# A change to a kernel

A Trainium2 kernel in raw Bass. Each change is traced through the code before it is run; then its result is given, and at the end why.

## The inputs

The reference program's inputs, by name, type and shape:

~~~text
L0_attn_x: float32 [8, 1024, 256]
L0_attn_Wa: float32 [256, 16]
L0_attn_ba: float32 [16]
L0_attn_We: float32 [256, 16]
L0_attn_be: float32 [16]
L0_attn_Wi: float32 [256, 256]
L0_attn_Wo: float32 [256, 256]
L0_attn_Wv: float32 [256, 256]
L0_attn_Wout: float32 [256, 256]
L0_attn_chi: float32 [16]
L0_attn_beta_p: float32 [16]
L0_attn_iv_p: float32 [16]
L0_attn_ov_p: float32 [16]
L0_ffn_wqkv: float32 [2, 256, 1536]
L0_ffn_q_scale: float32 [2, 64]
L0_ffn_k_scale: float32 [2, 64]
L0_ffn_wo: float32 [2, 512, 256]
L0_ffn_ln_g: float32 [2, 256]
L0_ffn_ln_b: float32 [2, 256]
L0_ffn_w1: float32 [2, 256, 1364]
L0_ffn_b1: float32 [2, 1364]
L0_ffn_w2: float32 [2, 682, 256]
L0_ffn_b2: float32 [2, 256]
L0_c: float32 [8, 256]
L0_wmod: float32 [256, 1536]
~~~

## The kernel

This version passes the check below. Parts that the changes do not touch are left out, as marked.

~~~python
from contextlib import ExitStack
import numpy as np
import concourse.bass as bass
from concourse import mybir
F32 = mybir.dt.float32
BF16 = mybir.dt.bfloat16
ALU = mybir.AluOpType
ACT = mybir.ActivationFunctionType
AX = mybir.AxisListType
P = 128
B, T, D = 8, 1024, 256
NT = T // P
DC = D // P
# ... lines 14 to 28 left out
NEXT = -(-(NU * MU - AHEAD) // 4)
CV_BANKS = (4, 5, 0, 1)
STATS = 4 * NT + 6
# ... lines 32 to 37 stand in the diff
FC = -(-HID // P)
FR = HID - (FC - 1) * P
LN_EPS = 1e-5
MASKED = -1e25
FREE = 1
SET_SILU, SET_ANGLE, SET_MOD, SET_ALL, ID_ALL = 3, 7, 23, 37, 7
def build(nc, x, Wa, ba, We, be, Wi, Wo, Wv, Wout, Wout_sw, head_vec, sgn, wqkv, q_scale, k_scale,
          wo, ln_g, ln_b, w1, b1, w2, b2, c, wmod, rope, mask, out):
    mod_d = nc.dram_tensor("mod_d", (B, 6 * D), F32, kind="Internal").ap()
    tab_d = nc.dram_tensor("tab_d", (NT, P, LAYERS * 4 * LD), F32, kind="Internal").ap()
    x1_d = nc.dram_tensor("x1_d", (B, T, D), F32, kind="Internal").ap()
    parts_d = nc.dram_tensor("parts_d", (2, PART, D, T), BF16, kind="Internal").ap()
    ctx = ExitStack()
    with ctx:
# ... lines 52 to 63 left out
        wqkv_sb = res("wqkv_sb", [P, LAYERS, DC, 3 * INNER])
        wo_sb = res("wo_sb", [P, LAYERS, INNER // P, D])
        w1_sb = res("w1_sb", [P, LAYERS, DC, 2 * HID])
        w2_sb = res("w2_sb", [P, LAYERS, FC, D])
        b1_sb = res("b1_sb", [P, LAYERS, 2, FC])
# ... lines 69 to 73 left out
        with ExitStack() as scope_a:
            tmp = nested(scope_a)
            modA = tmp("modA", [P, 3, D])
# ... lines 77 to 81 left out
            with ExitStack() as scope:
                tmp = nested(scope)
                wmod_sb = tmp("wmod_sb", [P, DC, 6 * D])
                cT = tmp("cT", [P, DC, B])
                ce = tmp("ce", [P, DC, B])
                modsb = tmp("modsb", [B, 6 * D])
                sg = tmp("sg", [B, 2, D])
# ... lines 89 to 94 left out
                scl = tmp("scl", [P, LAYERS, 4, LD])
                tabs = tmp("tabs", [P, NT, LAYERS, 4, LD])
# ... lines 97 to 111 left out
            den = tmp("den", [P, NT // NH, G])
        vt, cvT = hn, hT
        with ExitStack() as scope:
# ... lines 115 to 121 stand in the diff
                mask=tmp(f"mask_s{s}", [P, 2 * P]),
                x1n=tmp(f"x1n_s{s}", [P, 6]),
                uT=tmp(f"uT_s{s}", [P, LAYERS, 2 * P + 4]),
                big=tmp(f"big_s{s}", [P, LH, 2 * P]),
                pT=tmp(f"pT_s{s}", [P, LH, 2, P]),
                qz=tmp(f"qz_s{s}", [P, LH, P]),
                kT=tmp(f"kT_s{s}", [P, LAYERS, LH // 2, 2 * P]),
                v=tmp(f"v_s{s}", [P, LAYERS, 2, INNER]),
                oT=tmp(f"oT_s{s}", [P, INNER // P, P]),
                ush=tmp(f"ush_s{s}", [P, P]),
                crow=tmp(f"crow_s{s}", [1, LAYERS, P]),
# ... lines 133 to 145 left out
            ) | {"bk": 4 * s} for s in range(2)]
        psum = ctx.enter_context(nc.psum_tensor("psum", [P, 8, HALF], F32))
# ... lines 148 to 155 left out
        s_set_out = sem("s_set_out")
        s_x_in = sem("s_x_in")
        s_mod_in = sem("s_mod_in")
# ... lines 159 to 194 left out
        s_xs0_in = sem("s_xs0_in")
        s_xs_in = sem("s_xs_in")
        s_tab_in = sem("s_tab_in")
        s_zero = sem("s_zero")
        for s in range(2):
            S[s].update({"s_" + n: sem(f"s{s}_{n}") for n in (
                "mask_in ln0_ag ln0_rs ln0 uT_ps carry uT qkv sq vev ssum "
                "rn rope kn qkT_ps qz kT s_ps sm exp rz pn pT_ps pT o_ps oT kvprev "
                "wo_ps u1 sh_ps sh ub ln_ag ln_rs hl hl_ps hlT g_ps gelu act w2_ps u2 "
                "oo out").split()})
        X, Y = S
        def half(l, it, do, prev=True):
            before = (1 - l, it - 1 if l == 0 else it)
            for step in ("Xw2 Ys2 XuT Ys3 Xq01 Yp Xq2a Ywoa Ywob Xt Ysh Xq2b Xs0 Xs1 Xs2 Yh Xs3 Yw1a Yw1b "
                         "Xp | Yw2 Xwoa YuT Xwob Yq0a Xsh Yq0b Yq2a Xh Yq2b Xw1a Yt Xw1b Ys0 Ys1").split():
                if step == "|":
                    prev, before = True, (l, it)
                elif step[0] == "X":
# ... lines 213 to 218 stand in the diff
                tile(next(tiles))
            for q in range(AHEAD):
# ... lines 221 to 228 left out
        def _(sp):
# ... lines 230 to 235 left out
            def x_load(dst, b):
                return sp.dma_start(dst[:].unsqueeze(1), x.rearrange("b (t p) d -> p b t d", p=P)[:, bass.ds(b, 1)])
            x_load(hn, 0).then_inc(s_x_in, 16)
            with nc.allow_non_contiguous_dma("small set-up vectors"):
# ... lines 240 to 247 left out
                for l in range(LAYERS):
                    for n, v in ((0, q_scale), (1, k_scale)):
                        load(scl[:, l, n, :], v[l].partition_broadcast(P))
                        load(scl[:, l, 2 + n, 0:LD // 2], v[l, LD // 2:LD].partition_broadcast(P))
                        load(scl[:, l, 2 + n, LD // 2:LD], v[l, 0:LD // 2].partition_broadcast(P))
                load(wi_sb[:, 0], Wi.rearrange("(k p) n -> p k n", p=P))
                load(wi_sb[:, 1], Wo.rearrange("(k p) n -> p k n", p=P))
                load(wvea[:, :, 0:D], Wv.rearrange("(k p) n -> p k n", p=P))
                load(wvea[:, :, D:D + H], We.rearrange("(k p) n -> p k n", p=P))
# ... lines 257 to 265 stand in the diff
                sp.dma_start(tab_d.rearrange("t p (l n) -> l p t n", l=LAYERS)[l],
# ... lines 267 to 276 stand in the diff
                modulation(b)
                sp.wait_ge(s_vg, b * (2 * NG))
                sp.nop(nofuse=True)
                x_load(hn, b).then_inc(s_x_in, 16)
            def split_out(b):
# ... lines 282 to 287 left out
                for k in range(4):
                    sp.wait_ge(s_parts_out[k], FREE + b * 32 + 32)
                    sp.nop(nofuse=True)
            def stacks(b, g, prev=True):
# ... lines 292 to 297 left out
                for qk, order in ((0, PAIRS_Q), (1, PAIRS_K)):
                    for s, part in enumerate(order):
# ... lines 300 to 316 left out
            def x1_out(b):
                sp.wait_ge(s_x1, FREE + b * NT + NT)
                sp.nop(nofuse=True)
                sp.dma_start(x1_d.rearrange("b (t p) d -> p b t d", p=P)[:, bass.ds(b, 1)], xr[:].unsqueeze(1)).then_inc(s_x1_out, 16)
            def batch(b, more):
                for u in range(1, NU):
# ... lines 323 to 325 left out
                    if u == NU - 4 and more:
                        next_x(b + 1)
                if more:
                    split_out(b + 1)
                    stacks(b + 1, 0)
                    stacks(b + 1, 1)
                    maxima_in(b + 1, 0)
# ... lines 333 to 339 stand in the diff
                stacks(0, g, prev=False)
            maxima_in(0, 0)
            with nc.allow_non_contiguous_dma("small set-up vectors"):
                for l in range(LAYERS):
# ... lines 344 to 348 left out
                    for n in range(2):
                        o = n * HID
                        load_f(b1_sb[:, l, n, 0:FC - 1], b1[l, o:o + (FC - 1) * P].rearrange("(k p) -> p k", p=P))
                        load_f(b1_sb[0:FR, l, n, FC - 1:FC], b1[l, o + (FC - 1) * P:o + HID].unsqueeze(1))
                    load_f(b2_sb[:, l], b2[l].partition_broadcast(P))
                    load_f(lnv[:, l, 0], ln_g[l].rearrange("(k p) -> p k", p=P))
                    load_f(lnv[:, l, 1], ln_b[l].rearrange("(k p) -> p k", p=P))
            with sp.Fori(0, B - 1) as b:
                batch(b, True)
# ... lines 358 to 407 stand in the diff
        @block.tensor
        def _(pe):
# ... lines 410 to 412 left out
            for n in range(3):
                for k in range(DC):
                    mm = pe.matmul(psum[0:B, n, :], cT[:, k, :], wmod_sb[:, k, n * HALF:(n + 1) * HALF],
# ... lines 416 to 471 left out
            def st(b, e, pair):
                u, kc = e // NT, e % NT
                if kc == 0 and pair == 0:
                    pe.wait_ge(s_m_in[u % 2], FREE + b * (48 * NG) + 48 * (u // 2 + 1))
                if 2 * e + pair >= 2:
                    pe.wait_ge(s_exp, b * (NU * 16) + (2 * e + pair - 1))
# ... lines 478 to 504 left out
            def out_tile(b, t):
# ... lines 506 to 509 left out
                if t >= 2:
                    pe.wait_ge(s_x1, FREE + b * NT + t - 1)
# ... lines 512 to 515 left out
            def start(b, last=None):
                interleave(lambda q: score_job(b, q), lambda t: last is not None and out_tile(last, t),
                           lambda: maxima(b, 0))
                if last is not None:
                    pe.wait_ge(s_x1, FREE + last * NT + NT)
                st(b, 0, 0)
                st(b, 0, 1)
            def batch(b, more):
                for e in range(NU * NT):
                    u, kc = e // NT, e % NT
                    jobs = range(min(AHEAD + 4 * e, NU * MU), min(AHEAD + 4 * e + 4, NU * MU))
                    ahead = e - NEXT
# ... lines 528 to 575 left out
            def w2_block(w, l, n):
                bk = w["bk"]
                hid = w["pT"][:].rearrange("p h k n -> p (h k) n")
                pe.wait_ge(w["s_act"], n * FC + FC)
                for cc in range(FC):
                    rows = P if cc < FC - 1 else FR
                    mm = pe.matmul(psum[:, bk, 0:D], hid[0:rows, cc, :], w2_sb[0:rows, l, cc, :],
                                   start=(cc == 0), stop=(cc == FC - 1))
                mm.then_inc(w["s_w2_ps"], 1)
            def blk(name, w, l, it, prev=True):
                n, bk = it * 2 + l, w["bk"]
# ... lines 587 to 589 left out
                elif name == "uT":
                    src = w["u0"] if l == 0 else w["u"]
                    if l == 0:
                        pe.wait_ge(w["s_ln0"], it * 3 + 3)
# ... lines 594 to 610 left out
                elif name == "t":
                    qk = w["big"][:].rearrange("p h n -> p (h n)")
                    pe.wait_ge(w["s_kn"], n + 1)
# ... lines 614 to 645 left out
                elif name in ("woa", "wob"):
                    if name == "woa":
                        pe.wait_ge(w["s_oT"], n + 1)
                    half_k = INNER // P // 2
                    for k in range(half_k) if name == "woa" else range(half_k, 2 * half_k):
                        mm = pe.matmul(psum[:, bk + 1, 0:D], w["oT"][:, k, :], wo_sb[:, l, k, :],
                                       start=(k == 0), stop=(k == INNER // P - 1))
                    if name == "wob":
                        mm.then_inc(w["s_wo_ps"], 1)
                elif name == "sh":
                    pe.wait_ge(w["s_u1"], n + 1)
                    pe.matmul(psum[:, bk + 2, 0:P], turned[:], w["u"][:, P:D], start=True, stop=True) \
                        .then_inc(w["s_sh_ps"], 1)
                elif name == "h":
                    pe.wait_ge(w["s_hl"], n * 2 + 2)
                    for k in range(DC):
                        mm = pe.transpose(psum[:, bk, k * P:(k + 1) * P], w["hl"][:, k * P:(k + 1) * P], ident[:])
                    mm.then_inc(w["s_hl_ps"], 1)
                elif name in ("w1a", "w1b"):
                    if name == "w1a":
                        pe.wait_ge(w["s_hlT"], n * 2 + 2)
                    for m in range(2 * FC - 2) if name == "w1a" else range(2 * FC - 2, 2 * FC):
                        cc, rows = m % FC, P if m % FC < FC - 1 else FR
                        col = (HID if m < FC else 0) + cc * P
                        for k in range(DC):
                            mm = pe.matmul(psum[0:rows, bk + 1 + m // 4, (m % 4) * P:(m % 4 + 1) * P],
                                           w1_sb[:, l, k, col:col + rows], w["hlT"][:, k, :],
                                           start=(k == 0), stop=(k == DC - 1))
                        if m % 4 == 3:
# ... lines 675 to 694 stand in the diff
            act.activation(ce[:], cT[:], ACT.Exp, scale=-1.0).then_inc(s_set_act, 1)
            act.activation(he[:, 0:3], hv[:, 0:3], ACT.Exp, scale=-1.0).then_inc(s_set_act, 1)
# ... lines 697 to 712 left out
            def batch(b, more):
                for e in range(NU * NT):
                    for pair in range(2):
                        act.wait_ge(s_st_ps, b * (NU * 16) + (2 * e + pair + 1))
                        if e >= 2:
                            act.wait_ge(s_pv, b * (NU * NT) + (e - 1))
                        act.activation(pr[:, e % 2, 2 * pair:2 * pair + 2, :], psum[:, 2 * pair:2 * pair + 2, :],
# ... lines 720 to 723 left out
                if more:
# ... lines 725 to 736 left out
            def blk(name, w, l, it):
                n, bk = it * 2 + l, w["bk"]
# ... lines 739 to 743 left out
                elif name == "V":
                    act.wait_ge(w["s_qkv"], n * 2 + 2)
                    act.wait_ge(w["s_kvprev"], FREE + it * 4)
                    act.activation(w["v"][:, l, 1, :], psum[:, bk + 2, :], ACT.Copy).then_inc(w["s_vev"], 1)
# ... lines 748 to 754 left out
                elif name == "E":
                    for h in range(LH):
                        if h % 4 == 0:
                            act.wait_ge(w["s_sm"], n * 4 + (h // 4 * 2 + 2))
# ... lines 759 to 762 left out
                elif name == "C":
# ... lines 764 to 768 left out
                    act.activation(w["oT"][:].rearrange("p a n -> p (a n)"), psum[:, bk, :], ACT.Copy) \
                        .then_inc(w["s_oT"], 1)
                elif name == "H":
                    act.wait_ge(w["s_hl_ps"], n + 1)
                    for k in range(DC):
                        act.activation(w["hlT"][:, k, :], psum[:, bk, k * P:(k + 1) * P], ACT.Identity,
                                       scale=lnv[:, l, 0, k:k + 1], bias=lnv[:, l, 1, k:k + 1]).then_inc(w["s_hlT"], 1)
                elif name == "D":
                    gl = w["pT"][:].rearrange("p h k n -> p (h k) n")
                    for cc in range(FC):
# ... lines 779 to 781 left out
                        act.activation(gl[0:rows, cc, :], psum[0:rows, bk + 1 + cc // 4, (cc % 4) * P:(cc % 4 + 1) * P],
                                       ACT.Gelu, bias=b1_sb[0:rows, l, 1, cc:cc + 1]).then_inc(w["s_gelu"], 1)
            def turn(l, it, prev=True):
                before = (1 - l, it - 1 if l == 0 else it)
                if prev:
                    blk("E", Y, *before)
                blk("A", X, l, it)
                if prev:
                    blk("C", Y, *before)
                blk("B", X, l, it)
                blk("V", X, l, it)
                blk("E", X, l, it)
                if prev:
                    blk("D", Y, *before)
                blk("C", X, l, it)
                blk("A", Y, l, it)
                blk("H", X, l, it)
                blk("V", Y, l, it)
# ... lines 800 to 815 stand in the diff
            def link(ins):
                chain[0] += 1
# ... lines 818 to 835 left out
            link(dve.tensor_tensor(cT[:], cT[:], ce[:], ALU.mult))
# ... lines 837 to 840 left out
            link(dve.tensor_scalar(hc[:, 2], he[:, 0], float(np.pi), None, ALU.mult))
            link(dve.tensor_scalar(hc[:, 3], hc[:, 2], -1.0, float(np.pi / 2), ALU.mult, ALU.add))
            assert chain[0] == SET_ANGLE
            link(dve.tensor_tensor(hc[:, 0], he[:, 1], he[:, 2], ALU.mult))
            link(dve.tensor_tensor(hc[:, 0], hc[:, 0], he[:, 3], ALU.mult))
# ... lines 846 to 874 left out
            def split_block(b, n):
                c0, ps = b * (4 * BLOCKS), psum[:, 6 + n % 2, :]
                dve.wait_ge(s_proj, b * BLOCKS + n + 1)
                dve.wait_ge(s_parts_out[n % 4], FREE + b * 32 + 16 * (n // 4))
# ... lines 879 to 893 left out
            def gates(b):
# ... lines 895 to 898 left out
                dve.tensor_scalar(zt[:, :, H:NEA], zt[:, :, H:NEA], 1e-8, None, ALU.mult).then_inc(s_gate, 1)
            def maximum(b, q):
                u, m, kh = q // MU, (q % MU) // NH, q % NH
                dve.wait_ge(s_s_ps, b * (NU * MU) + (q + 1))
                dve.tensor_reduce(mx[:, u % 2, m, kh:kh + 1], psum[:, 6 + kh, :], AX.X, ALU.max).then_inc(s_max, 1)
# ... lines 904 to 917 left out
            def rows(b, u):
                dve.wait_ge(s_mT_ps, b * NU + u + 1)
                dve.wait_ge(s_m_in[u % 2], FREE + b * (48 * NG) + 48 * (u // 2))
                dve.tensor_copy(mrow[:, u % 2, :], bank_bf16(4 + u % 2)[0:PART * TU, 0:P]).then_inc(s_mrow, 1)
            def normalise(b, u):
# ... lines 923 to 928 left out
                dve.tensor_tensor(den[:], ov[:, :, :, DH + 1], zt[:, t0:t0 + nt, H + G * g:H + G * (g + 1)], ALU.mult).then_inc(s_den, 1)
# ... lines 930 to 948 left out
            def batch(b, more):
                for e in range(NU * NT):
# ... lines 951 to 961 left out
                    if more:
# ... lines 963 to 973 left out
                if more:
# ... lines 975 to 979 left out
                if more:
                    gates(b + 1)
                    start(b + 1, last=b)
# ... lines 983 to 985 left out
            dve.wait_ge(s_mod_in, 16)
            dve.wait_ge(s_ln1, LN1_ALL)
# ... lines 988 to 993 stand in the diff
                split_block(0, n)
            logits(0, False)
            gates(0)
            start(0)
            with dve.Fori(0, B - 1) as b:
                batch(b, True)
            batch(B - 1, False)
            def ln0(w, s, t, it):
                x1 = xs[:, s, bass.ds(t, 1), :].rearrange("p o d -> p (o d)")
                dve.bn_stats(w["x1n"][:], x1).then_inc(w["s_ln0_ag"], 1)
                dve.wait_ge(w["s_ln0_ag"], it * 2 + 1)
                dve.nop(nofuse=True)
                dve.bn_aggr(w["mv0"][:], w["x1n"][:]).then_inc(w["s_ln0_ag"], 1)
            def ln0_end(w, s, t, it):
                x1 = xs[:, s, bass.ds(t, 1), :].rearrange("p o d -> p (o d)")
                dve.wait_ge(w["s_ln0_rs"], it * 2 + 2)
                dve.tensor_scalar(w["u0"][:], x1, w["mv0"][:, 0:1], w["rs0"][:], ALU.subtract, ALU.mult).then_inc(w["s_ln0"], 1)
                dve.wait_ge(w["s_ln0"], it * 3 + 1)
                dve.tensor_tensor(w["u0"][:], w["u0"][:], modF[:, s, 1], ALU.mult).then_inc(w["s_ln0"], 1)
                dve.wait_ge(w["s_ln0"], it * 3 + 2)
                dve.tensor_tensor(w["u0"][:], w["u0"][:], modF[:, s, 0], ALU.add).then_inc(w["s_ln0"], 1)
            def finish_layer(w, l, n):
                dve.wait_ge(w["s_w2_ps"], n + 1)
                dve.wait_ge(w["s_ub"], n + 1)
                dve.tensor_tensor(w["u"][:], psum[:, w["bk"], 0:D], w["u"][:], ALU.add).then_inc(w["s_u2"], 1)
            def finish(w, s, t, it):
# ... lines 1020 to 1029 stand in the diff
                    if prev:
                        finish_layer(w, 1 - l, n - 1)
# ... lines 1032 to 1038 stand in the diff
                elif name == "A2":
                    sq = w["pT"][:].rearrange("p h k n -> p (h k n)")[:, 0:2 * INNER].rearrange("p (h d) -> p h d", d=LD)
                    qk = psum[:, bk:bk + 2, :].rearrange("p a (h d) -> p a h d", d=LD)
                    rot = flat[:, 0:2 * INNER].rearrange("p (a h d) -> p a h d", a=2, d=LD)
                    rs = flat[:, 2 * INNER:4 * INNER].rearrange("p (a h d) -> p a h d", a=2, d=LD)
                    dve.wait_ge(s_tab_in, it * 16 + 16)
                    dve.wait_ge(w["s_sq"], n + 1)
                    dve.tensor_reduce(w["ss"][:], sq, AX.X, ALU.add).then_inc(w["s_ssum"], 1)
                    dve.tensor_tensor(rot, qk, tab[:, l, 0:2].unsqueeze(2).broadcast_to([P, 2, LH, LD]), ALU.mult) \
                        .then_inc(w["s_rope"], 1)
                    hd = LD // 2
                    for lo, hi in ((0, hd), (hd, 0)):
                        ins = dve.tensor_tensor(rs[:, :, :, lo:lo + hd], qk[:, :, :, hi:hi + hd],
                                                tab[:, l, 2:4, lo:lo + hd].unsqueeze(2).broadcast_to([P, 2, LH, hd]), ALU.mult)
# ... lines 1053 to 1058 left out
                    dve.tensor_tensor(rot[:, 1], rot[:, 1], w["rn"][:, LH:2 * LH].unsqueeze(2).broadcast_to([P, LH, LD]), ALU.mult) \
                        .then_inc(w["s_kn"], 1)
                elif name == "B1":
                    dve.wait_ge(w["s_qkT_ps"], n * 2 + 2)
                    dve.wait_ge(w["s_kvprev"], FREE + it * 4)
                    dve.tensor_copy(w["kT"][:, l, :, P:2 * P], psum[:, bk + 1, :].rearrange("p (m q) -> p m q", q=P)) \
                        .then_inc(w["s_kT"], 1)
                elif name in ("B2", "B2a", "B2b", "B2c"):
                    if name == "B2":
                        dve.wait_ge(w["s_mask_in"], it * 16 + 16)
                        dve.wait_ge(w["s_rn"], n * 4 + 4)
                    for h in {"B2": range(0, 2), "B2a": range(2, 4), "B2b": range(4, 6), "B2c": range(6, 8)}[name]:
# ... lines 1071 to 1073 left out
                        ins = dve.tensor_tensor_reduce(out=w["big"][:, h, :],
                                                       in0=psum[:, bk + h // 2, (h % 2) * 2 * P:(h % 2 + 1) * 2 * P],
                                                       in1=w["mask"][:], scale=w["rn"][:, h:h + 1], scalar=-3.4e38,
                                                       op0=ALU.add, op1=ALU.max, accum_out=w["mx"][:, h:h + 1])
                    if name in ("B2a", "B2c"):
                        a = 0 if name == "B2a" else 4
                        ins.then_inc(w["s_sm"], 1)
                        dve.wait_ge(w["s_sm"], n * 4 + (a // 2 + 1))
                        dve.tensor_scalar(w["mx"][:, a:a + 4], w["mx"][:, a:a + 4], -1.0, None, ALU.mult).then_inc(w["s_sm"], 1)
                elif name == "B3":
                    for m in range(4):
# ... lines 1085 to 1087 left out
                        for h in (2 * m, 2 * m + 1):
                            ins = dve.tensor_scalar(w["big"][:, h, :], w["big"][:, h, :], w["rz"][:, h:h + 1], None, ALU.mult)
                        ins.then_inc(w["s_pn"], 1)
                elif name == "C1":
                    dve.wait_ge(w["s_wo_ps"], n + 1)
                    dve.tensor_tensor(w["u"][:], psum[:, bk + 1, 0:D], (w["u0"] if l == 0 else w["u"])[:], ALU.add) \
                        .then_inc(w["s_u1"], 1)
                elif name == "C2":
                    dve.wait_ge(w["s_u1"], n + 1)
                    dve.bn_stats(w["st"][:, 0, :], w["u"][:, 0:P]).then_inc(w["s_ln_ag"], 1)
                    dve.wait_ge(w["s_sh_ps"], n + 1)
                    dve.tensor_copy(w["ush"][:], psum[:, bk + 2, 0:P]).then_inc(w["s_sh"], 1)
# ... lines 1100 to 1106 stand in the diff
                    dve.bn_aggr(w["mv"][:], w["st"][:].rearrange("p a n -> p (a n)")).then_inc(w["s_ln_ag"], 1)
                elif name == "C3":
                    dve.wait_ge(w["s_ln_rs"], n * 2 + 2)
                    for k, src in ((0, w["u"][:, 0:P]), (1, w["ush"][:])):
                        dve.tensor_scalar(w["hl"][:, k * P:(k + 1) * P], src, w["mv"][:, 0:1], w["rs"][:], ALU.subtract, ALU.mult) \
                            .then_inc(w["s_hl"], 1)
                elif name == "D1":
                    dve.wait_ge(w["s_hl_ps"], n + 1)
                    for k in range(DC):
                        dve.tensor_scalar(w["hlT"][:, k, :], psum[:, bk, k * P:(k + 1) * P], lnv[:, l, 0, k:k + 1],
                                          lnv[:, l, 1, k:k + 1], ALU.mult, ALU.add).then_inc(w["s_hlT"], 1)
                elif name == "D2":
# ... lines 1119 to 1123 left out
                    for cc in range(FC):
                        rows, m = (P if cc < FC - 1 else FR), FC + cc
                        dve.scalar_tensor_tensor(out=gl[0:rows, cc, :],
                                                 in0=psum[0:rows, bk + 1 + m // 4, (m % 4) * P:(m % 4 + 1) * P],
# ... lines 1128 to 1203 stand in the diff
                gp.sem_inc(s, FREE)
            gp.memset(ident[:], 0.0).then_inc(s_id, 1)
            gp.wait_ge(s_id, 1)
# ... lines 1207 to 1213 left out
            for n, base in enumerate((1, 1 - P)):
# ... lines 1215 to 1221 left out
            def norm(b):
# ... lines 1223 to 1225 left out
                gp.tensor_scalar(rs1[:], mv1[:, :, 1], LN_EPS, 1.0, ALU.add, ALU.mult).then_inc(s_ln1, 1)
# ... lines 1227 to 1231 left out
                for t in range(NT):
                    gp.tensor_scalar(hn[:, t, :], hn[:, t, :], mv1[:, t, 0:1], rs1[:, t:t + 1], ALU.subtract, ALU.mult) \
# ... lines 1234 to 1236 left out
            gp.wait_ge(s_set_out, 16 * (1 + LAYERS))
# ... lines 1238 to 1248 left out
            def modulate(b):
                gp.wait_ge(s_mod_in, b * 16 + 16)
                gp.wait_ge(s_ln1, b * LN1_ALL + LN1_ALL)
                gp.nop(nofuse=True)
                gp.tensor_tensor(hn[:], hn[:], modA[:, 1].unsqueeze(1).broadcast_to([P, NT, D]), ALU.mult).then_inc(s_hn, 1)
                gp.wait_ge(s_hn, b * 2 + 1)
                gp.nop(nofuse=True)
                gp.tensor_tensor(hn[:], hn[:], modA[:, 0].unsqueeze(1).broadcast_to([P, NT, D]), ALU.add).then_inc(s_hn, 1)
            def values(b, g):
# ... lines 1258 to 1265 left out
                gp.tensor_tensor(vg[:, g % 2, :, :, 0:DH], vt[:, :, G * DH * g:G * DH * (g + 1)].rearrange("p t (h i) -> p t h i", i=DH),
                                 e.unsqueeze(3).broadcast_to([P, NT, G, DH]), ALU.mult).then_inc(s_vg, 1)
                gp.tensor_copy(vg[:, g % 2, :, :, DH], e).then_inc(s_vg, 1)
            def batch(b, more):
                values(b, 0)
                values(b, 1)
                gp.wait_ge(s_x1, FREE + b * NT)
                gp.nop(nofuse=True)
                gp.tensor_tensor(wga[:], wfold[:], modA[:, 2].unsqueeze(1).broadcast_to([P, DC, D]), ALU.mult).then_inc(s_wga, 1)
                values(b, 2)
                values(b, 3)
                if more:
                    norm(b + 1)
                    modulate(b + 1)
            with gp.Fori(0, B - 1) as b:
                batch(b, True)
            batch(B - 1, False)
            def ln0(w, it):
                gp.wait_ge(w["s_ln0_ag"], it * 2 + 2)
                gp.nop(nofuse=True)
                gp.tensor_scalar(w["rs0"][:], w["mv0"][:, 1:2], LN_EPS, 1.0, ALU.add, ALU.mult).then_inc(w["s_ln0_rs"], 1)
# ... lines 1287 to 1293 stand in the diff
                    gp.nop(nofuse=True)
                    gp.tensor_scalar(w["ss"][:], w["ss"][:], 1e-24, None, ALU.max).then_inc(w["s_rn"], 1)
                    for half_h in (slice(LH, 2 * LH), slice(0, LH)):
                        gp.wait_ge(w["s_rn"], n * 4 + 1)
                        gp.nop(nofuse=True)
                        gp.tensor_tensor(w["rn"][:, half_h], w["ss"][:, half_h], neghalf[:, 0:LH], ALU.pow).then_inc(w["s_rn"], 1)
                    gp.wait_ge(w["s_rn"], n * 4 + 3)
                    gp.nop(nofuse=True)
                    gp.tensor_scalar(w["rn"][:, 0:LH], w["rn"][:, 0:LH], 8.0, 1.0, ALU.mult, ALU.mult).then_inc(w["s_rn"], 1)
# ... lines 1303 to 1308 stand in the diff
                    gp.wait_ge(w["s_ln_ag"], n * 3 + 3)
                    gp.nop(nofuse=True)
                    gp.tensor_scalar(w["rs"][:], w["mv"][:, 1:2], LN_EPS, 1.0, ALU.add, ALU.mult).then_inc(w["s_ln_rs"], 1)
# ... lines 1312 to 1358 stand in the diff
    inv = (n(1.0) / n(10000.0) ** (half / n(LD))).astype(n)
    t = np.arange(T, dtype=n)
    fr = t[:, None] * inv[None, :]
    fr = np.concatenate([fr, fr], -1)
    base = (half + n(0.4 * LD)) / n(1.4 * LD)
# ... lines 1364 to 1371 left out
    mask = np.stack([keep & ((k >= 0) | (w > 0)) for w in range(NT)])
    return rope, np.where(mask, 0.0, MASKED).astype(n)
def kernel(**inputs):
# ... lines 1375 to 1377 left out
    rope, mask = _constants()
# ... lines 1379 to 1399 left out
~~~

## The check

Each version is built for the chip and then run in the instruction-level simulator with its race detector on. The run must end, and the outputs must be finite and agree with the reference within bounds. A version can fail by a data race, a semaphore race, a deadlock, NaN or inf, wrong values, a read of memory that it has not written, or a refusal by the build. The simulator fills memory that was never written with NaN and refuses most reads of bytes that still belong to an earlier tile.

## Change 1, to the kernel above

~~~diff
--- before.py
+++ after.py
@@ -32,6 +32,7 @@
 STACK_IN = 16 * 2 * len(PAIRS_Q)
 VW = 32
 NEA = 2 * H
+PAIRS = B // 2
 LAYERS, LH, LD = 2, 8, 64
 INNER = LH * LD
 HID = 682
@@ -115,7 +116,9 @@
             tmp = nested(scope)
             tab = tmp("tab", [P, LAYERS, 4, LD])
             xs = tmp("xs", [P, 2, NT, D])
-            modF = tmp("modF", [P, 2, 3, D])
+            modF = tmp("modF", [P, 2, 2, D])
+            zero = tmp("zero", [P, P])
+            gateF = tmp("gateF", [P, 2, D])
             S = [dict(
                 u0=tmp(f"u0_s{s}", [P, D]),
                 u=tmp(f"u_s{s}", [P, D]),
@@ -213,6 +216,18 @@
                     do(step[1:], X, l, it)
                 elif prev:
                     do(step[1:], Y, *before)
+        def windows(eng, step):
+            def pair(i, more):
+                with eng.Fori(1, NT - 1) as t:
+                    step(i, t, i * NT + t)
+                step(i, NT - 1, i * NT + (NT - 1))
+                if more:
+                    step(i + 1, 0, i * NT + NT)
+            with eng.Fori(0, PAIRS - 1) as i:
+                pair(i, True)
+            pair(PAIRS - 1, False)
+        def is_window(t, n):
+            return isinstance(t, int) and t == n
         def interleave(score, tile, rows, behind=0):
             tiles = iter(range(NT))
             for _ in range(5):
@@ -257,9 +272,16 @@
                 load(wvea[:, :, D + H:D + NEA], Wa.rearrange("(k p) n -> p k n", p=P))
                 load(bias_ea[:, 0:H], be.partition_broadcast(P))
                 load(bias_ea[:, H:NEA], ba.partition_broadcast(P))
+            md = mod_d.rearrange("b n -> (b n)")
+            def modulation(b):
+                sp.dma_start(modA[:].rearrange("p a d -> p (a d)"),
+                             md[bass.ds(b * (6 * D), 3 * D)].partition_broadcast(P)).then_inc(s_mod_in, 16)
             sp.wait_ge(s_set_dve, SET_MOD)
             sp.nop(nofuse=True)
             sp.dma_start(mod_d, modsb[:]).then_inc(s_set_out, 16)
+            sp.wait_ge(s_set_out, 16)
+            sp.nop(nofuse=True)
+            modulation(0)
             sp.wait_ge(s_set_dve, SET_ALL)
             sp.nop(nofuse=True)
             for l in range(LAYERS):
@@ -267,10 +289,6 @@
                              tabs[:, :, l].rearrange("p t a d -> p t (a d)")).then_inc(s_set_out, 16)
             sp.wait_ge(s_set_out, 16 * (1 + LAYERS))
             sp.nop(nofuse=True)
-            md = mod_d.rearrange("b n -> (b n)")
-            def modulation(b):
-                sp.dma_start(modA[:].rearrange("p a d -> p (a d)"),
-                             md[bass.ds(b * (6 * D), 3 * D)].partition_broadcast(P)).then_inc(s_mod_in, 16)
             def next_x(b):
                 sp.wait_ge(s_wga, b)
                 sp.nop(nofuse=True)
@@ -333,7 +351,6 @@
                 x1_out(b)
                 if more:
                     x_in(b + 1)
-            modulation(0)
             x_in(0, prev=False)
             split_out(0)
             for g in range(2):
@@ -358,50 +375,54 @@
             batch(B - 1, False)
             sp.wait_ge(s_x1_out, B * 16)
             sp.nop(nofuse=True)
-            with sp.Fori(0, B // 2) as i:
-                for w in S:
-                    sp.wait_ge(w["s_out"], FREE + i * (16 * NT))
+            def pair_in(i, last):
+                done, lo, hi = (s_xs_in, NT - 1, NT) if last else (s_xs0_in, 0, NT - 1)
+                for s in range(2):
+                    if last:
+                        sp.dma_start(gateF[:, s], md[bass.ds(i * (12 * D) + (6 * s + 5) * D, D)].partition_broadcast(P)) \
+                            .then_inc(done, 16)
+                    else:
+                        sp.dma_start(modF[:, s].rearrange("p a d -> p (a d)"),
+                                     md[bass.ds(i * (12 * D) + (6 * s + 3) * D, 2 * D)].partition_broadcast(P)).then_inc(done, 16)
+                    sp.dma_start(xs[:, s, lo:hi].unsqueeze(1),
+                                 x1_d.rearrange("b (t p) d -> p b t d", p=P)[:, bass.ds(i * 2 + s, 1), lo:hi]).then_inc(done, 16)
+            def tables(t, it, wait):
+                if wait:
+                    for w in S:
+                        sp.wait_ge(w["s_kn"], it * 2)
+                        sp.nop(nofuse=True)
+                sp.dma_start(tab[:].rearrange("p l a d -> p (l a d)"),
+                             tab_d[bass.ds(t, 1)].rearrange("o p n -> p (o n)")).then_inc(s_tab_in, 16)
+            def masks(w, t, it, wait):
+                if wait:
+                    sp.wait_ge(w["s_sm"], it * 8)
                     sp.nop(nofuse=True)
-                for s in range(2):
-                    sp.dma_start(modF[:, s].rearrange("p a d -> p (a d)"),
-                                 md[bass.ds(i * (12 * D) + (6 * s + 3) * D, 3 * D)].partition_broadcast(P)).then_inc(s_xs0_in, 16)
-                for lo, hi, done in ((0, 1, s_xs0_in), (1, NT, s_xs_in)):
-                    for s in range(2):
-                        sp.dma_start(xs[:, s, lo:hi].unsqueeze(1),
-                                     x1_d.rearrange("b (t p) d -> p b t d", p=P)[:, bass.ds(i * 2 + s, 1), lo:hi]).then_inc(done, 16)
-                sp.wait_ge(s_zero, i * 8 + 10)
+                sp.dma_start(w["mask"][:], mask[bass.ds(t, 1)].rearrange("o p n -> p (o n)")).then_inc(w["s_mask_in"], 16)
+            def store(w, s, i, t, it):
+                sp.wait_ge(w["s_oo"], it * 2 + 2)
                 sp.nop(nofuse=True)
-                def tables(t, it, wait):
-                    if wait:
-                        for w in S:
-                            sp.wait_ge(w["s_kn"], it * 2)
-                            sp.nop(nofuse=True)
-                    sp.dma_start(tab[:].rearrange("p l a d -> p (l a d)"),
-                                 tab_d[bass.ds(t, 1)].rearrange("o p n -> p (o n)")).then_inc(s_tab_in, 16)
-                def masks(w, t, it, wait):
-                    if wait:
-                        sp.wait_ge(w["s_sm"], it * 8)
+                sp.dma_start(out.rearrange("(i j) (t p) d -> i j t p d", j=2, p=P)[bass.ds(i, 1), s, bass.ds(t, 1)]
+                             .rearrange("o q p d -> p (o q d)"), w["o"][:]).then_inc(w["s_out"], 16)
+            def window(i, t, it, prev=True):
+                before = (i - 1, NT - 1) if is_window(t, 0) else (i, t - 1)
+                tables(t, it, prev)
+                for s, w in enumerate(S):
+                    masks(w, t, it, prev)
+                    if prev:
+                        store(w, s, *before, it - 1)
+                if is_window(t, NT - 1) and not isinstance(i, int):
+                    for w in S:
+                        sp.wait_ge(w["s_ln0"], it * 3 + 3)
                         sp.nop(nofuse=True)
-                    sp.dma_start(w["mask"][:], mask[bass.ds(t, 1)].rearrange("o p n -> p (o n)")).then_inc(w["s_mask_in"], 16)
-                def store(w, s, t, it):
-                    sp.wait_ge(w["s_oo"], it * 2 + 2)
-                    sp.nop(nofuse=True)
-                    sp.dma_start(out.rearrange("(i j) (t p) d -> i j t p d", j=2, p=P)[bass.ds(i, 1), s, bass.ds(t, 1)]
-                                 .rearrange("o q p d -> p (o q d)"), w["o"][:]).then_inc(w["s_out"], 16)
-                def window(t, it, prev):
-                    tables(t, it, prev)
-                    masks(X, t, it, prev)
-                    if prev:
-                        store(X, 0, t - 1, it - 1)
-                    masks(Y, t, it, prev)
-                    if prev:
-                        store(Y, 1, t - 1, it - 1)
-                window(0, i * NT, False)
-                with sp.Fori(1, NT) as t:
-                    window(t, i * NT + t, True)
-                last = i * NT + (NT - 1)
-                store(X, 0, NT - 1, last)
-                store(Y, 1, NT - 1, last)
+                    pair_in(i + 1, False)
+                if is_window(t, 0) and prev:
+                    pair_in(i, True)
+            pair_in(0, False)
+            pair_in(0, True)
+            window(0, 0, 0, prev=False)
+            windows(sp, window)
+            for s, w in enumerate(S):
+                store(w, s, PAIRS - 1, NT - 1, PAIRS * NT - 1)
             for w in S:
                 sp.wait_ge(w["s_out"], FREE + 16 * (B // 2) * NT)
                 sp.nop(nofuse=True)
@@ -675,20 +696,18 @@
                             mm.then_inc(w["s_g_ps"], 1)
                 else:
                     raise ValueError(name)
-            def first(name, w, l, it):
-                blk(name, w, l, it, prev=l == 1)
             pe.wait_ge(s_wf, 16 * loads[1])
-            with pe.Fori(0, B // 2) as i:
-                half(0, i * NT, first, prev=False)
-                half(1, i * NT, first)
-                with pe.Fori(1, NT) as t:
-                    for l in range(LAYERS):
-                        half(l, i * NT + t, blk)
-                last = i * NT + (NT - 1)
-                w2_block(X, 1, last * 2 + 1)
-                for name in ("s2", "s3", "p", "woa", "wob", "sh", "h", "w1a", "w1b"):
-                    blk(name, Y, 1, last)
-                w2_block(Y, 1, last * 2 + 1)
+            half(0, 0, lambda name, w, l, it: blk(name, w, l, it, prev=l == 1), prev=False)
+            half(1, 0, blk)
+            def window(i, t, it):
+                for l in range(LAYERS):
+                    half(l, it, blk)
+            windows(pe, window)
+            last = PAIRS * NT - 1
+            w2_block(X, 1, last * 2 + 1)
+            for name in ("s2", "s3", "p", "woa", "wob", "sh", "h", "w1a", "w1b"):
+                blk(name, Y, 1, last)
+            w2_block(Y, 1, last * 2 + 1)
         @block.scalar
         def _(act):
             act.wait_ge(s_wts, 16 * loads[0])
@@ -800,16 +819,15 @@
                 blk("D", X, l, it)
                 blk("B", Y, l, it)
             act.wait_ge(s_wf, 16 * loads[1])
-            with act.Fori(0, B // 2) as i:
-                act.wait_ge(s_zero, i * 8 + 10)
-                turn(0, i * NT, prev=False)
-                turn(1, i * NT)
-                with act.Fori(1, NT) as t:
-                    for l in range(LAYERS):
-                        turn(l, i * NT + t)
-                last = i * NT + (NT - 1)
-                for name in "ECD":
-                    blk(name, Y, 1, last)
+            act.wait_ge(s_zero, 9)
+            turn(0, 0, prev=False)
+            turn(1, 0)
+            def window(i, t, it):
+                for l in range(LAYERS):
+                    turn(l, it)
+            windows(act, window)
+            for name in "ECD":
+                blk(name, Y, 1, PAIRS * NT - 1)
         @block.vector
         def _(dve):
             chain = [0]
@@ -988,6 +1006,7 @@
             dve.tensor_tensor(hn[:], hn[:], modA[:, 1].unsqueeze(1).broadcast_to([P, NT, D]), ALU.mult).then_inc(s_hn, 1)
             dve.wait_ge(s_hn, 1)
             dve.tensor_tensor(hn[:], hn[:], modA[:, 0].unsqueeze(1).broadcast_to([P, NT, D]), ALU.add).then_inc(s_hn, 1)
+            dve.wait_ge(s_set_out, 16 * (1 + LAYERS))
             for c in range(4):
                 take_hT(0, c)
             for n in range(BLOCKS):
@@ -1020,10 +1039,10 @@
                 x1 = xs[:, s, bass.ds(t, 1), :].rearrange("p o d -> p (o d)")
                 dve.wait_ge(w["s_u2"], it * 2 + 2)
                 dve.wait_ge(w["s_out"], FREE + it * 16)
-                dve.tensor_tensor(w["o"][:], w["u"][:], modF[:, s, 2], ALU.mult).then_inc(w["s_oo"], 1)
+                dve.tensor_tensor(w["o"][:], w["u"][:], gateF[:, s], ALU.mult).then_inc(w["s_oo"], 1)
                 dve.wait_ge(w["s_oo"], it * 2 + 1)
                 dve.tensor_tensor(w["o"][:], w["o"][:], x1, ALU.add).then_inc(w["s_oo"], 1)
-            def blk(name, w, l, it, prev=True):
+            def blk(name, w, l, t, it, prev=True):
                 n, bk = it * 2 + l, w["bk"]
                 flat = w["big"][:].rearrange("p h n -> p (h n)")
                 if name == "F":
@@ -1032,7 +1051,8 @@
                 elif name == "U":
                     uT = w["uT"][:, l]
                     dve.wait_ge(w["s_uT_ps"], n + 1)
-                    dve.tensor_copy(uT[:, P + 1:P + 2], uT[:, 2 * P + 1:2 * P + 2]).then_inc(w["s_carry"], 1)
+                    dve.tensor_copy(uT[:, P + 1:P + 2], zero[:, 0:1] if is_window(t, 0) else uT[:, 2 * P + 1:2 * P + 2]) \
+                        .then_inc(w["s_carry"], 1)
                     dve.wait_ge(w["s_carry"], n + 1)
                     dve.tensor_copy(uT[:, 0:2 * (P + 2)].rearrange("p (a n) -> p a n", a=2)[:, :, 0:P],
                                     psum[:, bk, 0:D].rearrange("p (a n) -> p a n", a=2)).then_inc(w["s_uT"], 1)
@@ -1100,7 +1120,8 @@
                     dve.wait_ge(w["s_sh"], n * 3 + 1)
                     dve.tensor_copy(w["ush"][0:1, :], w["crow"][:, l]).then_inc(w["s_sh"], 1)
                     dve.wait_ge(w["s_sh"], n * 3 + 2)
-                    dve.tensor_copy(w["crow"][:, l], psum[0:1, bk + 2, 0:P]).then_inc(w["s_sh"], 1)
+                    dve.tensor_copy(w["crow"][:, l], zero[0:1, :] if is_window(t, NT - 1) else psum[0:1, bk + 2, 0:P]) \
+                        .then_inc(w["s_sh"], 1)
                     dve.bn_stats(w["st"][:, 1, :], w["ush"][:]).then_inc(w["s_ln_ag"], 1)
                     dve.wait_ge(w["s_ln_ag"], n * 3 + 2)
                     dve.nop(nofuse=True)
@@ -1128,76 +1149,80 @@
                                                  scalar=b1_sb[0:rows, l, 0, cc:cc + 1], in1=gl[0:rows, cc, :],
                                                  op0=ALU.add, op1=ALU.mult).then_inc(w["s_act"], 1)
             def turn(l, t, it, prev=True, ahead=True):
-                before = (1 - l, it - 1 if l == 0 else it)
-                blk("F", X, l, it, prev)
-                blk("U", X, l, it)
+                t_before = NT - 1 if is_window(t, 0) else t - 1
+                before = (0, t, it) if l == 1 else (1, t_before, it - 1)
+                t_next = 0 if is_window(t, NT - 1) else t + 1
+                blk("F", X, l, t, it, prev)
+                blk("U", X, l, t, it)
                 if prev:
                     blk("B2b", Y, *before)
                     blk("B2c", Y, *before)
                     if l == 0:
-                        finish(X, 0, t - 1, it - 1)
+                        finish(X, 0, t_before, it - 1)
                     blk("B3", Y, *before)
-                blk("A2", X, l, it)
+                blk("A2", X, l, t, it)
                 if prev:
                     blk("C1", Y, *before)
-                blk("B1", X, l, it)
+                blk("B1", X, l, t, it)
                 if prev:
                     blk("C2", Y, *before)
-                blk("B2", X, l, it)
+                blk("B2", X, l, t, it)
                 if prev:
                     blk("C3", Y, *before)
-                blk("B2a", X, l, it)
+                blk("B2a", X, l, t, it)
                 if prev:
                     blk("D1", Y, *before)
-                blk("B2b", X, l, it)
-                blk("B2c", X, l, it)
-                blk("B3", X, l, it)
+                blk("B2b", X, l, t, it)
+                blk("B2c", X, l, t, it)
+                blk("B3", X, l, t, it)
                 if prev:
                     blk("D2", Y, *before)
                 if l == 1 and ahead:
                     for s in range(2):
-                        ln0(S[s], s, t + 1, it + 1)
-                blk("F", Y, l, it, prev)
-                blk("U", Y, l, it)
-                blk("C1", X, l, it)
-                blk("C2", X, l, it)
-                blk("C3", X, l, it)
-                blk("A2", Y, l, it)
+                        ln0(S[s], s, t_next, it + 1)
+                blk("F", Y, l, t, it, prev)
+                blk("U", Y, l, t, it)
+                blk("C1", X, l, t, it)
+                blk("C2", X, l, t, it)
+                blk("C3", X, l, t, it)
+                blk("A2", Y, l, t, it)
                 if prev and l == 0:
-                    finish(Y, 1, t - 1, it - 1)
-                blk("B1", Y, l, it)
-                blk("D2", X, l, it)
-                blk("B2", Y, l, it)
-                blk("B2a", Y, l, it)
+                    finish(Y, 1, t_before, it - 1)
+                blk("B1", Y, l, t, it)
+                blk("D2", X, l, t, it)
+                blk("B2", Y, l, t, it)
+                blk("B2a", Y, l, t, it)
                 if l == 1 and ahead:
                     for s in range(2):
-                        ln0_end(S[s], s, t + 1, it + 1)
+                        ln0_end(S[s], s, t_next, it + 1)
             dve.wait_ge(s_wf, 16 * loads[1])
-            dve.nop(nofuse=True)
-            with dve.Fori(0, B // 2) as i:
-                dve.wait_ge(s_zero, i * 8 + 10)
-                dve.wait_ge(s_xs0_in, i * 64 + 64)
-                for s in range(2):
-                    ln0(S[s], s, 0, i * NT)
-                for s in range(2):
-                    ln0_end(S[s], s, 0, i * NT)
-                turn(0, 0, i * NT, prev=False)
-                dve.wait_ge(s_xs_in, i * 32 + 32)
-                turn(1, 0, i * NT)
-                with dve.Fori(1, NT - 1) as t:
-                    for l in range(LAYERS):
-                        turn(l, t, i * NT + t)
-                last = i * NT + (NT - 1)
-                for l in range(LAYERS):
-                    turn(l, NT - 1, last, ahead=False)
-                finish_layer(X, 1, last * 2 + 1)
-                for name in ("B2b", "B2c"):
-                    blk(name, Y, 1, last)
-                finish(X, 0, NT - 1, last)
-                for name in ("B3", "C1", "C2", "C3", "D1", "D2"):
-                    blk(name, Y, 1, last)
-                finish_layer(Y, 1, last * 2 + 1)
-                finish(Y, 1, NT - 1, last)
+            dve.wait_ge(s_zero, 9)
+            dve.wait_ge(s_xs0_in, 64)
+            for s in range(2):
+                ln0(S[s], s, 0, 0)
+            for s in range(2):
+                ln0_end(S[s], s, 0, 0)
+            turn(0, 0, 0, prev=False)
+            turn(1, 0, 0)
+            dve.wait_ge(s_xs_in, 64)
+            def window(i, t, it):
+                ahead = not (is_window(t, NT - 1) and isinstance(i, int))
+                turn(0, t, it)
+                if is_window(t, NT - 1) and ahead:
+                    dve.wait_ge(s_xs0_in, i * 64 + 128)
+                turn(1, t, it, ahead=ahead)
+                if is_window(t, 0):
+                    dve.wait_ge(s_xs_in, i * 64 + 64)
+            windows(dve, window)
+            t, last = NT - 1, PAIRS * NT - 1
+            finish_layer(X, 1, last * 2 + 1)
+            for name in ("B2b", "B2c"):
+                blk(name, Y, 1, t, last)
+            finish(X, 0, t, last)
+            for name in ("B3", "C1", "C2", "C3", "D1", "D2"):
+                blk(name, Y, 1, t, last)
+            finish_layer(Y, 1, last * 2 + 1)
+            finish(Y, 1, t, last)
         @block.gpsimd
         def _(gp):
             for s in (s_x1, *s_parts_out, *s_m_in, *(w[n] for w in S for n in ("s_out", "s_kvprev"))):
@@ -1287,7 +1312,7 @@
                 gp.wait_ge(w["s_ln0_rs"], it * 2 + 1)
                 gp.nop(nofuse=True)
                 gp.tensor_tensor(w["rs0"][:], w["rs0"][:], neghalf[:, 0:1], ALU.pow).then_inc(w["s_ln0_rs"], 1)
-            def blk(name, w, l, it):
+            def blk(name, w, l, t, it):
                 n = it * 2 + l
                 if name == "A":
                     gp.wait_ge(w["s_ssum"], n + 1)
@@ -1303,6 +1328,10 @@
                 elif name == "C":
                     gp.wait_ge(w["s_o_ps"], n + 1)
                     gp.nop(nofuse=True)
+                    if is_window(t, NT - 1):
+                        gp.memset(w["v"][:, l, 0, :], 0.0).then_inc(w["s_kvprev"], 1)
+                        gp.memset(w["kT"][:, l, :, 0:P], 0.0).then_inc(w["s_kvprev"], 1)
+                        return
                     gp.tensor_copy(w["v"][:, l, 0, :], w["v"][:, l, 1, :]).then_inc(w["s_kvprev"], 1)
                     gp.tensor_copy(w["kT"][:, l, :, 0:P], w["kT"][:, l, :, P:2 * P]).then_inc(w["s_kvprev"], 1)
                 elif name == "D":
@@ -1312,47 +1341,35 @@
                     gp.wait_ge(w["s_ln_rs"], n * 2 + 1)
                     gp.nop(nofuse=True)
                     gp.tensor_tensor(w["rs"][:], w["rs"][:], neghalf[:, 0:1], ALU.pow).then_inc(w["s_ln_rs"], 1)
-            def turn(l, it, prev=True, ahead=True):
-                before = (1 - l, it - 1 if l == 0 else it)
-                blk("A", X, l, it)
+            def turn(l, t, it, prev=True, ahead=True):
+                before = (0, t, it) if l == 1 else (1, NT - 1 if is_window(t, 0) else t - 1, it - 1)
+                blk("A", X, l, t, it)
                 if prev:
                     blk("D", Y, *before)
                     blk("C", Y, *before)
                 if l == 1 and ahead:
                     for w in S:
                         ln0(w, it + 1)
-                blk("D", X, l, it)
-                blk("A", Y, l, it)
-                blk("C", X, l, it)
+                blk("D", X, l, t, it)
+                blk("A", Y, l, t, it)
+                blk("C", X, l, t, it)
             gp.wait_ge(s_x1_out, B * 16)
             gp.nop(nofuse=True)
+            zeros = [w["qz"][:] for w in S] + [zero[:]] + [z for w in S for z in (w["kT"][:, :, :, 0:P], w["v"][:, :, 0, :], w["crow"][:])]
+            for n, buf in enumerate(zeros):
+                gp.memset(buf, 0.0).then_inc(s_zero, 1)
+                gp.wait_ge(s_zero, n + 1)
+                gp.nop(nofuse=True)
             for w in S:
-                gp.memset(w["qz"][:], 0.0).then_inc(s_zero, 1)
-            gp.wait_ge(s_zero, 2)
-            gp.nop(nofuse=True)
-            with gp.Fori(0, B // 2) as i:
-                for w in S:
-                    gp.wait_ge(w["s_out"], FREE + i * (16 * NT))
-                    gp.nop(nofuse=True)
-                for s in range(2):
-                    w = S[s]
-                    for k, buf in enumerate((w["uT"][:, :, 2 * P + 1:2 * P + 2], w["kT"][:, :, :, 0:P], w["v"][:, :, 0, :],
-                                             w["crow"][:])):
-                        gp.memset(buf, 0.0).then_inc(s_zero, 1)
-                        gp.wait_ge(s_zero, i * 8 + (2 + 4 * s + k + 1))
-                        gp.nop(nofuse=True)
-                for w in S:
-                    ln0(w, i * NT)
-                turn(0, i * NT, prev=False)
-                turn(1, i * NT)
-                with gp.Fori(1, NT - 1) as t:
-                    for l in range(LAYERS):
-                        turn(l, i * NT + t)
-                last = i * NT + (NT - 1)
-                for l in range(LAYERS):
-                    turn(l, last, ahead=False)
-                for name in "DC":
-                    blk(name, Y, 1, last)
+                ln0(w, 0)
+            turn(0, 0, 0, prev=False)
+            turn(1, 0, 0)
+            def window(i, t, it):
+                turn(0, t, it)
+                turn(1, t, it, ahead=not (is_window(t, NT - 1) and isinstance(i, int)))
+            windows(gp, window)
+            for name in "DC":
+                blk(name, Y, 1, NT - 1, PAIRS * NT - 1)
 def _constants():
     n = np.float32
     half = np.arange(0, LD, 2, dtype=n)
~~~

### Trace

1. Hunks in order.
   - Adds `PAIRS` = 4.
   - Shrinks `modF` to [P,2,2,D]; adds `zero` [P,P] and `gateF` [P,2,D].
   - Adds `windows` and `is_window`.
   - SP set-up: `modulation(0)` moves up behind `s_set_out` 16.
   - SP second phase: `pair_in`, tables, masks and stores run through `windows`; `s_xs0_in`, `s_xs_in` recounted; waits on `s_out` and `s_zero` go.
   - PE and ACT: pair loop replaced; ACT waits `s_zero` 9.
   - DVE: new wait on `s_set_out`; `gateF` in `finish`; `zero` as source in U and C2; a `t` argument; new waits.
   - GpSimd: one set of nine memsets; block C clears `v` and `kT` history at t = 7.

2. Set-up. `modulation(0)` reads `mod_d` after `sp.wait_ge(s_set_out, 16)`; only the `mod_d` store has been issued then, so 16 means that store has landed. `modA` belongs to `scope_a`, outside the nested set-up scope, so `tabs` does not share its bytes. Formerly `s_mod_in` also told DVE that `tabs` had been stored. Can DVE now overwrite `tabs` early? It touches `hn`, which is loaded at the very start beside the set-up buffers, then waits `s_set_out, 16 * (1 + LAYERS)` = 48 before `take_hT`. PE and ACT work on projections follows `hT`; GpSimd has its own wait for 48; SP waits for 48 before `x_in`. That closes the question.

3. Sequence of windows. NT = 8. Explicit start: it = 0. In `pair(0)`, t = 1..6 gives it 1..6, then it = 7, then step(1, 0, 8). Pair 2 ends with step(3, 0, 24); `pair(3, False)` covers 25..31. Each of the 32 windows occurs once on every engine. The tail uses it = 31.

4. Previous indices. At t = 0 DVE takes `t_before` = 7 and `before` = (1, 7, it-1). At register t = 1, t-1 is 0. At t = 7, `t_next` = 0. SP at t = 0 stores (i-1, 7), with i already the new pair. All agree.

5. Prefetch of `xs` 0..6 and `modF`, pair 0, it = 7. SP first runs `store(w, s, *before, it - 1)`, waiting `s_oo` ≥ 6*2+2 = 14 for X and Y. Those increments end the `finish` reading tile 6. It then waits `s_ln0` ≥ 24, the third operation of `ln0_end` for window 7, after its `modF` reads. Are any old reads of 0..6 left? Window 7 and its finish read only tile 7. None is left. DVE reads new tile 0 in `turn(1, 7, 7)` after `s_xs0_in` ≥ 0*64+128 = 128: two `modF` and two `xs` DMAs per pair make 64, so 128 is both pairs in full. Middle pair 2 gives 256, the fourth batch. The last pair has an int i: no prefetch, no wait, and `ahead` is false on DVE and GpSimd alike.

6. `gateF` and tile 7. At it = 8 SP waits both `s_oo` ≥ 16, then runs `pair_in(1, True)`. The `finish` of window 7 read old `gateF` on its first operation and tile 7 on its second, both before count 16. DVE waits `s_xs_in` ≥ 1*64+64 = 128 at the end of window 0, before any finish of the new pair or `ln0` of tile 7. For pair 0 the wait for 64 stands after `turn(1, 0, 0)`. Four DMAs of 16 match. Increments of the next batch cannot meet an earlier wait, since SP issues that batch only after DVE work beyond the wait.

7. Deadlock. SP at it = 7 needs the finishes of `turn(0, 7, 7)`, which stand ahead of DVE's wait for 128. At it = 8 it issues tables and masks before each stream's blocking store: X's finish precedes A2 X, and the Y mask is issued before the Y store, whose finish comes before B1 Y. `s_ln0` 24 was reached in window 6. GpSimd waits for window 8's `ln0_ag` inside turn 1, and DVE issues that work before C2 X. No cycle appears.

8. Zeroing. The list has 2 `qz` + 1 `zero` + 6 history buffers = 9, each followed by its own wait; DVE and ACT wait for 9. Who writes `zero` before U reads it? The third memset, behind that wait. The dropped memset of `uT` column 2P+1 is covered: at t = 0 the carry into P+1 comes from `zero[:, 0:1]`, [P,1] to [P,1], and the second copy of U then writes P+2..2P+1. Later windows read that written column.

9. `crow`. At t = 7 the old row goes to `ush`, then `zero[0:1, :]`, [1,128], goes to `crow[:, l]`, [1,128]. `s_sh` still gets three increments, and window 0 of the next pair shifts in zeros. All are SBUF operands at partition 0, legal for DVE.

10. `kT` and `v` history. GpSimd block C at t = 7 waits `s_o_ps` ≥ n+1, so PE has used this layer's history, then clears both. Two increments per layer and four per window keep `FREE + it * 4` exact. At it = 8, ACT and DVE wait for 33 before V and B1, as eight windows give 32 plus FREE. Can the unwaited adjacent memsets conflict? They write different buffers. The Trainium skill (GPSIMD reference) says Pool program order does not synchronise cores; nothing here reads the preceding memset without a semaphore.

11. Removed waits. SP no longer waits `s_out` or `s_zero` first. The old code already issued `modF` and `xs` after `s_x1_out` alone. `tab` and `mask` now do likewise; GpSimd memset neither, and its batch values feed PE before `s_x1`. Each `out` DMA follows `s_oo`, whose finish waited for `s_out` ≥ FREE, so the initial `sem_inc` cannot mix with it. The final count 1+16*32 matches.

12. PE. `half(1, 0, blk)` now gives Y layer-0 blocks before "|" prev=True where `first` gave False. The printed blocks among them (woa, wob, sh, h, w1a, w1b) do not use prev. `Yw2` comes after "|" with l = 1, as before. s2, s3 and p are left out at 614 to 645. In `half(0)` the lambda still suppresses w2 for both streams. At it = 8, layer 0, w2 runs for n-1 = 15, matching DVE's F.

13. Space and operands. Growth is 128 elements per partition, 512 bytes if fp32. The gate slice at (6s+5)*D and the modulation slice of 2*D from (6s+3)*D cover the old three rows. The DMA shapes [P,1,7,D] and [P,1,1,D] agree on both sides.

14. Forecast: no fault found. The riskiest access is the prefetch into `xs` and `modF` during window 7; the stores' `s_oo` waits plus `s_ln0, it * 3 + 3` close its write side, and `s_xs0_in, i * 64 + 128` closes its read side. Remaining doubt lies with the omitted PE blocks and the unseen SBUF total.

Verdict before the run: it passes the check (chance of passing: 88 in 100).

### Result

The version passed the check.

## Why change 1 passed

A near version read memory that it had not written, or went out of bounds:

~~~text
RuntimeError: Attempt to read data for sbuf tensor crow_s1 (id: 99) accessed memory that's uninitialized
~~~

From that version to this one:

~~~diff
--- before.py
+++ after.py
@@ -820,5 +820,5 @@
                 blk("B", Y, l, it)
             act.wait_ge(s_wf, 16 * loads[1])
-            act.wait_ge(s_zero, 7)
+            act.wait_ge(s_zero, 9)
             turn(0, 0, prev=False)
             turn(1, 0)
@@ -1119,7 +1119,8 @@
                     dve.tensor_copy(w["ush"][:], psum[:, bk + 2, 0:P]).then_inc(w["s_sh"], 1)
                     dve.wait_ge(w["s_sh"], n * 3 + 1)
-                    dve.tensor_copy(w["ush"][0:1, :], zero[0:1, :] if is_window(t, 0) else w["crow"][:, l]).then_inc(w["s_sh"], 1)
+                    dve.tensor_copy(w["ush"][0:1, :], w["crow"][:, l]).then_inc(w["s_sh"], 1)
                     dve.wait_ge(w["s_sh"], n * 3 + 2)
-                    dve.tensor_copy(w["crow"][:, l], psum[0:1, bk + 2, 0:P]).then_inc(w["s_sh"], 1)
+                    dve.tensor_copy(w["crow"][:, l], zero[0:1, :] if is_window(t, NT - 1) else psum[0:1, bk + 2, 0:P]) \
+                        .then_inc(w["s_sh"], 1)
                     dve.bn_stats(w["st"][:, 1, :], w["ush"][:]).then_inc(w["s_ln_ag"], 1)
                     dve.wait_ge(w["s_ln_ag"], n * 3 + 2)
@@ -1196,5 +1197,5 @@
                         ln0_end(S[s], s, t_next, it + 1)
             dve.wait_ge(s_wf, 16 * loads[1])
-            dve.wait_ge(s_zero, 7)
+            dve.wait_ge(s_zero, 9)
             dve.wait_ge(s_xs0_in, 64)
             for s in range(2):
@@ -1355,5 +1356,5 @@
             gp.wait_ge(s_x1_out, B * 16)
             gp.nop(nofuse=True)
-            zeros = [w["qz"][:] for w in S] + [zero[:]] + [z for w in S for z in (w["kT"][:, :, :, 0:P], w["v"][:, :, 0, :])]
+            zeros = [w["qz"][:] for w in S] + [zero[:]] + [z for w in S for z in (w["kT"][:, :, :, 0:P], w["v"][:, :, 0, :], w["crow"][:])]
             for n, buf in enumerate(zeros):
                 gp.memset(buf, 0.0).then_inc(s_zero, 1)
~~~

The easiest place to break is the carried row `crow` for stream Y, because Y's layer-1 `C2` runs one window late, through `blk("C2", Y, *before)` in `turn(0, ...)`. Its index comes from `t_before = NT - 1 if is_window(t, 0) else t - 1`. On the loop's first trip (t = 1), `t - 1` is a register expression worth 0. `is_window` demands `isinstance(t, int)`, so it answers False.

The near version chose the zero row with `is_window(t, 0)` on the read of `crow` and did not memset `crow`. Y's late `C2` for window 0, layer 1 therefore took `w["crow"][:, l]`, before anything had written it. The message names `crow_s1`, stream Y; that it was this read is traced from the code. Later pairs would have taken a stale row there (not run).

This version reads `crow` always, memsets it once (nine memsets, both waits 9), and resets it with `is_window(t, NT - 1)`. Window 7 is always issued with an int, and its late Y block gets the int `NT - 1` in the following step, whose t is the literal 0, or, after the last pair, in the tail. The rule, from the code: `is_window` on a loop register's expression is always False. The late GpSimd `C` block is safe in the same way; `U` is never issued late, so its `is_window(t, 0)` sees the literal 0.

On a chip. No chip run of this version is shown, and a pass in the simulator leaves that open.

The trace in hindsight. The forecast was right, but the deciding risk was only half closed. Step 4 gives "At register t = 1, t-1 is 0", correct in value, without asking what `is_window` returns for it; step 9 follows `crow` at t = 7 without Y's late block.

Step 11 is false in "after `s_x1_out` alone": the old loop also waited for each `s_out` at `FREE + i * (16 * NT)`, which is 1 at i = 0.

The other counts hold: 14 and 16 on `s_oo`, 24 on `s_ln0`, 128 and 256 on `s_xs0_in`, 33 on `s_kvprev`, 513 at the end. Step 2's order of PE and ACT work and step 12's w2 for n-1 = 15 rest on left-out lines. The pass settles the doubts about the PE blocks and the SBUF total for the build and simulator.

To carry over. When a Python-time test on a window index picks an operand inside a software-pipelined loop, check every deferred call too: an index computed from the loop register equals the special window in value but fails the `isinstance` test.
